# A change to a kernel

A Trainium2 kernel in raw Bass. Each change is traced through the code before it is run; then its result is given, and at the end why.

## The inputs

From the reference program:

~~~python
kernel_name = 'mk_decoder_postln_d2_seqx_r4_f53d2a'
~~~

The reference program's inputs, by name, type and shape:

~~~text
x: float32 [16, 128, 512]
ctx_2048: float32 [16, 128, 512]
pos_BxS2: int32 [16, 128]
itok_BxS_4096_4607: int32 [16, 128]
mask_BxS2_bk0: bool [16, 128]
L0_attn_A_log: float32 [512, 16]
L0_attn_x_proj_w: float32 [32, 512]
L0_attn_x_proj_b: float32 [32]
L0_attn_dt_proj_w: float32 [512, 512]
L0_attn_dt_proj_b: float32 [512]
L0_attn_out_proj_w: float32 [512, 512]
L0_attn_out_proj_b: float32 [512]
L0_xattn_Wq: float32 [2048, 512]
L0_xattn_Wk: float32 [512, 512]
L0_xattn_Wv: float32 [512, 512]
L0_xattn_Wo: float32 [512, 2048]
L0_xattn_q_norm_w: float32 [128]
L0_xattn_k_norm_w: float32 [128]
L0_ffn_W_g: float32 [2048, 512]
L0_ffn_W_u: float32 [2048, 512]
L0_ffn_W_d: float32 [512, 2048]
L1_attn_Wq: float32 [512, 512]
L1_attn_Wk: float32 [128, 512]
L1_attn_Wv: float32 [128, 512]
L1_attn_Wo: float32 [512, 512]
L1_xattn_norm_w: float32 [512]
L1_xattn_wq: float32 [512, 512]
L1_xattn_wk: float32 [512, 512]
L1_xattn_wv: float32 [512, 512]
L1_xattn_wo: float32 [512, 512]
L1_xattn_wg: float32 [512, 512]
L1_ffn_gate_w: float32 [64, 512]
L1_ffn_mask_up_w: float32 [8, 512, 8]
L1_ffn_gate_proj_w: float32 [8, 352, 512]
L1_ffn_up_proj_w: float32 [8, 352, 512]
L1_ffn_down_proj_w: float32 [8, 512, 352]
L1_ffn_inv_map: int32 [8, 8]
~~~

## The kernel

This version passes the check below. Parts that the changes do not touch are left out, as marked.

~~~python
import concourse.bass as bass
from concourse import mybir
from contextlib import ExitStack
F32 = mybir.dt.float32
BF16 = mybir.dt.bfloat16
I32 = mybir.dt.int32
U8 = mybir.dt.uint8
ALU = mybir.AluOpType
ACT = mybir.ActivationFunctionType
AX = mybir.AxisListType
P = 128
SEQS = 16
D = 512
KB = D // P
ROUND = 12582912.0
class Frame:
# ... lines 17 to 27 left out
    def sb(self, name, shape, dt, stack=None):
        return (stack or self.stack).enter_context(self.nc.sbuf_tensor(name, shape, dt))
    def ps(self, name, shape, dt, stack):
        return stack.enter_context(self.nc.psum_tensor(name, shape, dt))
# ... lines 32 to 40 left out
class Count:
    def __init__(self, frame, name, per=1):
        self.sem, self.per = frame.sem(name), per
    def at(self, s, n=None):
        return s * self.per + (self.per if n is None else n)
class WeightLoader:
    def __init__(self, fr, st, tag, width=2048, buffers=2):
        self.fr = fr
# ... lines 49 to 53 left out
    def add(self, dram, high, low, func=ACT.Copy):
# ... lines 55 to 58 left out
    def sync(self, sp, low_done, first=0, last=None):
# ... lines 60 to 64 left out
    def scalar(self, act, first=0, last=None):
        for c, (src, high, _, func) in list(enumerate(self.chunks))[first:last]:
            act.wait_ge(self.loaded[c % self.N], 16 * (c // self.N + 1))
            act.activation(high, self.stage[c % self.N][:, 0:src.shape[1]], func).then_inc(self.high_done, 1)
    def vector(self, eng, low_done, first=0, last=None):
        if first:
            eng.wait_ge(low_done, first)
        for c, (src, high, low, _) in list(enumerate(self.chunks))[first:last]:
            eng.wait_ge(self.high_done, c + 1)
            if low is None:
                eng.sem_inc(low_done, 1)
            else:
                eng.tensor_tensor(low, self.stage[c % self.N][:, 0:src.shape[1]], high,
                                  ALU.subtract).then_inc(low_done, 1)
# ... lines 79 to 104 left out
class LayerNorm:
    STEPS = 5
    def __init__(self, fr, st, tag, eps=1e-5):
        self.fr, self.eps = fr, eps
# ... lines 109 to 113 left out
        self.steps = Count(fr, f"{tag}_ln_steps", self.STEPS)
        self.power = Count(fr, f"{tag}_ln_power")
        self.passed = fr.sem(f"{tag}_ln_passed")
    def vector(self, dve, s, branch, branch_free, factor=None):
        X, c = self.fr.X[:, s, :], self.steps
        if factor is None:
            dve.tensor_tensor(self.r[:, :], branch, X, ALU.add).then_inc(c.sem, 1)
        else:
            dve.scalar_tensor_tensor(self.r[:, :], branch, factor, X, ALU.mult, ALU.add).then_inc(c.sem, 1)
        dve.wait_ge(c.sem, c.at(s, 1))
        dve.sem_inc(branch_free, 1)
        self.statistics(dve, s)
    def statistics(self, dve, s):
        c = self.steps
# ... lines 128 to 134 left out
    def vector_end(self, dve, s):
        dve.wait_ge(self.power.sem, self.power.at(s))
        dve.tensor_scalar(self.fr.X[:, s, :], self.r[:, :], self.mv[:, 0:1], self.rstd[:, 0:1],
                          ALU.subtract, ALU.mult).then_inc(self.steps.sem, 1)
        dve.wait_ge(self.steps.sem, self.steps.at(s, 5))
    def gpsimd(self, pool, s):
        pool.wait_ge(self.steps.sem, self.steps.at(s, 4))
        pool.tensor_tensor(self.rstd[:, :], self.ve[:, :], self.fr.neghalf[:, 0:1],
                           ALU.pow).then_inc(self.power.sem, 1)
class QuarterNorm:
    QS = SEQS // 4
    def __init__(self, fr, st, tag, eps=1e-5):
        self.fr, self.eps = fr, eps
# ... lines 148 to 156 left out
    def vector(self, dve, q):
        if q:
            dve.wait_ge(self.aggr.sem, self.aggr.at(q - 1))
        for s in range(self.QS):
            dve.bn_stats(self.stats[:, s, :], self.fr.X[:, self.QS * q + s, :]).then_inc(self.stat.sem, 1)
        if q:
            dve.wait_ge(self.normed.sem, self.normed.at(q - 1))
        dve.wait_ge(self.stat.sem, self.stat.at(q))
        dve.sem_inc(self.passed, 1)
        for s in range(self.QS):
            a = dve.bn_aggr(self.mv[:, s, :], self.stats[:, s, :])
        a.then_inc(self.aggr.sem, 1)
        dve.wait_ge(self.aggr.sem, self.aggr.at(q, 1))
        dve.tensor_scalar(self.ve[:, :], self.mv[:, :, 1], self.eps, None, ALU.add).then_inc(self.aggr.sem, 1)
    def gpsimd(self, pool, q):
        pool.wait_ge(self.aggr.sem, self.aggr.at(q))
        pool.tensor_tensor(self.rstd[:, :], self.ve[:, :], self.fr.neghalf[:, 0:self.QS], ALU.pow).then_inc(self.power.sem, 1)
    def vector_end(self, dve, q):
        dve.wait_ge(self.power.sem, self.power.at(q))
        for s in range(self.QS):
            X = self.fr.X[:, self.QS * q + s, :]
            dve.tensor_scalar(X, X, self.mv[:, s, 0:1], self.rstd[:, s:s + 1], ALU.subtract, ALU.mult).then_inc(self.normed.sem, 1)
class Quantizer:
    STEPS = 5
    def __init__(self, fr, st, tag, least=None):
        self.fr, self.least = fr, least
# ... lines 183 to 187 left out
        self.steps = Count(fr, f"{tag}_q_steps", 6)
        self.done = Count(fr, f"{tag}_q_done")
    def vector(self, dve, s, y, inverse):
        c = self.steps
        dve.tensor_reduce(self.amax[:, :], y, AX.X, ALU.max, apply_absolute_value=True).then_inc(c.sem, 1)
        dve.wait_ge(c.sem, c.at(s, 1))
        least = self.least if self.least is not None else 0.0
        dve.tensor_scalar(inverse, self.amax[:, :], least, 1.0 / 127.0, ALU.max, ALU.mult).then_inc(c.sem, 1)
        dve.wait_ge(c.sem, c.at(s, 2))
        dve.reciprocal(self.s[:, :], inverse).then_inc(c.sem, 1)
        dve.wait_ge(c.sem, c.at(s, 3))
        dve.tensor_scalar(self.t[:, :], y, self.s[:, 0:1], 127.0, ALU.mult, ALU.min).then_inc(c.sem, 1)
        dve.wait_ge(c.sem, c.at(s, 4))
        dve.tensor_scalar(self.t[:, :], self.t[:, :], -128.0, ROUND, ALU.max, ALU.add).then_inc(c.sem, 1)
    def scalar(self, act, s):
        act.wait_ge(self.steps.sem, self.steps.at(s, 5))
        act.activation(self.q[:, :], self.t[:, :], ACT.Copy, bias=-ROUND).then_inc(self.steps.sem, 1)
def stage_ffn(fr, w_g, w_u, w_d):
    nc = fr.nc
    H = w_g.shape[1] // KB
    CH = 4
    CW = H // CH
    with ExitStack() as st:
        sg = fr.sb("f_sg", [P, KB, H], BF16, st)
        su = fr.sb("f_su", [P, KB, H], BF16, st)
        sd = fr.sb("f_sd", [P, H // P, D], BF16, st)
        wl = WeightLoader(fr, st, "f", 2048, 4)
        wlow = fr.sem("f_wlow")
        wl.add(w_g, sg[:, :, :].rearrange("p k h -> p (k h)"), None, ACT.Sign)
        wl.add(w_u, su[:, :, :].rearrange("p k h -> p (k h)"), None, ACT.Sign)
        wl.add(w_d, sd[:, :, :].rearrange("p k h -> p (k h)"), None, ACT.Sign)
        nchunks = len(wl.chunks)
        ln = LayerNorm(fr, st, "f")
        qz = Quantizer(fr, st, "f")
        stats = fr.sb("f_stats", [P, 6], F32, st)
        mv = fr.sb("f_mv", [P, 2], F32, st)
        ve = fr.sb("f_ve", [P, 1], F32, st)
# ... lines 225 to 231 stand in the diff
        pTl = [fr.sb(f"f_pTl{j}", [P, CW], BF16, st) for j in range(2)]
        ps_g = [fr.ps(f"f_psg{j}", [P, CW], F32, st) for j in range(2)]
        ps_u = [fr.ps(f"f_psu{j}", [P, CW], F32, st) for j in range(2)]
# ... lines 235 to 240 stand in the diff
        qT_ready = Count(fr, "f_qTready")
        g_done = Count(fr, "f_gdone", CH)
        u_done = Count(fr, "f_udone", CH)
        silu_done = Count(fr, "f_silud", CH)
        prod_done = Count(fr, "f_prodd", CH)
        turned = Count(fr, "f_turned", CH)
        high = Count(fr, "f_high", CH)
        low = Count(fr, "f_low", CH)
        down = Count(fr, "f_down", CH)
        out_read = Count(fr, "f_outread")
        block = st.enter_context(nc.Block())
        @block.sync
        def _(sp):
# ... lines 254 to 288 stand in the diff
                j = c % 2
                dve.wait_ge(high.sem, high.at(s, c + 1))
                dve.tensor_tensor(pTl[j][:, :], ps_t[j][:, :], pTh[j][:, :], ALU.subtract).then_inc(low.sem, 1)
# ... lines 292 to 345 stand in the diff
            def turn_q(s):
                pe.wait_ge(qz.steps.sem, qz.steps.at(s, 6))
# ... lines 348 to 354 stand in the diff
                    if first:
# ... lines 356 to 362 stand in the diff
                j = c % 2
                pe.wait_ge(prod_done.sem, prod_done.at(s, c + 1))
                for k in range(KB):
                    mm = pe.transpose(ps_t[j][:, k * P:(k + 1) * P], prod[j][:, k * P:(k + 1) * P], fr.ident[:, :])
                mm.then_inc(turned.sem, 1)
            def project(s, c, first):
                j = c % 2
                pe.wait_ge(low.sem, low.at(s, c + 1))
                if c == 0 and first:
                    pe.wait_ge(wl.high_done, nchunks)
                if c == 0 and not first:
                    pe.wait_ge(out_read.sem, out_read.at(s - 1))
                for k in range(KB):
                    for n, part in enumerate((pTh[j], pTl[j])):
# ... lines 377 to 396 stand in the diff
def stage_moe(fr, w_router, w_groups, inv_map, expert_id, part_mask, out):
    nc = fr.nc
    G, E = 8, 64
    GE = E // G
    IB = 3
    I = IB * P
    R = 3 * GE
    WCOLS = 2 * KB * I + IB * D + KB * R
    T = SEQS * P
    TQ = 4
    TW = T // TQ
    with ExitStack() as st:
        ln = QuarterNorm(fr, st, "m")
        router = fr.sb("m_router", [P, KB, E], F32, st)
        invf = fr.sb("m_invf", [E, E], F32, st)
        invi = fr.sb("m_invi", [E, E], I32, st)
        wrap = fr.sb("m_wrap", [E, E], F32, st)
        eid = fr.sb("m_eid", [E, 1], F32, st)
        pick = fr.sb("m_pick", [E, E], F32, st)
        pmask = fr.sb("m_pmask", [R, 2], F32, st)
        stage = fr.sb("m_stage", [P, WCOLS], F32, st)
        wh = [fr.sb(f"m_wh{j}", [P, WCOLS], BF16, st) for j in range(2)]
        wlo = [fr.sb(f"m_wl{j}", [P, WCOLS], BF16, st) for j in range(2)]
        xs = [fr.sb(f"m_xs{j}", [P, D], F32, st) for j in range(2)]
        xTf = [fr.sb(f"m_xTf{j}", [P, KB, P], F32, st) for j in range(2)]
        xTh = fr.sb("m_xTh", [P, KB, T], BF16, st)
        xTl = fr.sb("m_xTl", [P, KB, T], BF16, st)
# ... lines 424 to 442 left out
        bank = [fr.ps(f"m_bank{j}", [P, 512], F32, st) for j in range(8)]
        ps_g, ps_u, ps_d, ps_m = bank[0:2], bank[2:4], bank[4:6], bank[6:8]
        def part(buf, kind):
            n, size = {"gate": (0, KB * I), "up": (KB * I, KB * I), "down": (2 * KB * I, IB * D),
# ... lines 447 to 475 left out
        prod_done = Count(fr, "m_prodd", TQ * IB)
# ... lines 477 to 485 left out
        def _(sp):
# ... lines 487 to 491 left out
            with sp.Fori(1, G) as g:
# ... lines 493 to 500 left out
        def _(pool):
# ... lines 502 to 511 left out
            def groups(g, j, last=False):
                for q in range(TQ):
                    for b in range(IB):
                        n = IB * q + b
                        pool.wait_ge(prod_done.sem, prod_done.at(g, n + 1))
# ... lines 517 to 525 left out
            with pool.Fori(0, (SEQS - 2) // 2) as i:
# ... lines 527 to 534 left out
            with pool.Fori(0, (G - 2) // 2) as i:
# ... lines 536 to 540 left out
        def _(act):
            def x_high_slot(s, j):
                act.wait_ge(xTf_ready.sem, xTf_ready.at(s))
                act.activation(xTh[:, :, bass.ds(s * P, P)], bank[j][:, :].rearrange("p (k t) -> p k t", k=KB),
                               ACT.Copy).then_inc(xTh_ready.sem, 1)
            def w_high_part(g, j):
# ... lines 547 to 549 left out
                act.activation(wh[j][:, :], stage[:, :], ACT.Copy).then_inc(w_high.sem, 1)
            def group_rows(g, j):
                for h in range(2):
                    act.wait_ge(soft_turned.sem, soft_turned.at(g, h + 1))
                    act.activation(softT[j][:, h * 1024:(h + 1) * 1024],
                                   ps_m[h][0:R, :].bitcast(BF16), ACT.Copy).then_inc(softT_ready.sem, 1)
                for h in range(2):
                    act.wait_ge(moved.sem, moved.at(g, h + 1))
                    act.activation(move_h[:, h, :], ps_m[h][0:R, 0:I], ACT.Copy).then_inc(move_high.sem, 1)
            def groups(g, j, last=False):
                for q in range(TQ):
                    for b in range(IB):
# ... lines 562 to 564 left out
                        act.wait_ge(prod_done.sem, prod_done.at(g, n + 1))
                        act.activation(aTh[q % 2][:, b, :], prod[n % 2][:, :], ACT.Copy).then_inc(a_high.sem, 1)
# ... lines 567 to 570 left out
            with act.Fori(0, SEQS // 2) as i:
# ... lines 572 to 577 left out
            for q in range(4):
                act.activation(weT[:, q * 512:(q + 1) * 512], bank[q][0:E, :], ACT.Copy).then_inc(weT_ready, 1)
# ... lines 580 to 583 left out
            with act.Fori(0, (G - 2) // 2) as i:
# ... lines 585 to 588 left out
        def _(dve):
# ... lines 590 to 604 left out
            with dve.Fori(0, (SEQS - 2) // 2) as i:
# ... lines 606 to 688 left out
            def groups(g, j, first=False, last=False):
                for q in range(TQ):
                    for b in range(IB):
# ... lines 692 to 695 left out
                        dve.tensor_tensor(prod[n % 2][:, :], ps_u[n % 2][:, :], gated[n % 2][:, :],
                                          ALU.mult).then_inc(prod_done.sem, 1)
# ... lines 698 to 703 left out
                        if b == 0 and q >= 2 and last:
                            ln.vector_end(dve, q - 2)
# ... lines 706 to 713 left out
            with dve.Fori(0, (G - 2) // 2) as i:
# ... lines 715 to 717 left out
            ln.vector_end(dve, TQ - 2)
# ... lines 719 to 722 left out
            ln.vector_end(dve, TQ - 1)
        @block.tensor
        def _(pe):
# ... lines 726 to 739 left out
            def group_rows(g, j):
# ... lines 741 to 749 left out
                for h, kind in enumerate(("gate", "up")):
# ... lines 751 to 757 left out
            def up(g, q, b, j, first):
                n = IB * q + b
                if n == 0:
                    pe.wait_ge(move_ready.sem, move_ready.at(g))
                if not first or n >= 2:
                    pe.wait_ge(prod_done.sem, prod_done.at(g, n - 1))
                tok = slice(q * TW, (q + 1) * TW)
                for h, (ps, kind) in enumerate(((ps_g, "gate"), (ps_u, "up"))):
                    out = ps[n % 2][:, :]
                    cols = slice(b * P, (b + 1) * P)
                    pe.matmul(out, move[j][:, h, cols], softT[j][:, tok], start=True, stop=False)
                    for k in range(KB):
                        high, low = part(wh[j], kind)[:, k, cols], part(wlo[j], kind)[:, k, cols]
                        pe.matmul(out, high, xTh[:, k, tok], start=False, stop=False)
                        pe.matmul(out, high, xTl[:, k, tok], start=False, stop=False)
                        mm = pe.matmul(out, low, xTh[:, k, tok], start=False, stop=(k == KB - 1))
                mm.then_inc(up_done.sem, 1)
# ... lines 775 to 786 left out
            def groups(g, j, first=False, last=False):
                for q in range(TQ):
                    for b in range(IB):
                        up(g, q, b, j, first)
# ... lines 791 to 804 left out
            with pe.Fori(1, (SEQS - 2) // 2) as i:
# ... lines 806 to 825 left out
            with pe.Fori(0, (G - 2) // 2) as i:
# ... lines 827 to 831 left out
def rope_tables(fr, positions, freqs, norms, tables, wl, wlow):
# ... lines 833 to 838 left out
    with ExitStack() as st:
# ... lines 840 to 856 left out
        def _(sp):
# ... lines 858 to 860 left out
            for q in range(4):
                if q % 2 == 0:
                    wl.sync(sp, wlow, *((0, SPLIT[1]) if q == 0 else (SPLIT[1], None)))
# ... lines 864 to 869 left out
        def _(pool):
            wl.vector(pool, wlow, 0, SPLIT[0])
        @block.scalar
        def _(act):
            wl.scalar(act, 0, 6)
# ... lines 875 to 877 left out
            wl.scalar(act, 6)
        @block.vector
        def _(dve):
# ... lines 881 to 903 left out
            for q in range(4):
                if q == 2:
                    wl.vector(dve, wlow, SPLIT[0], SPLIT[2])
# ... lines 907 to 917 left out
            wl.vector(dve, wlow, SPLIT[2])
def stage_xattn(fr, positions, freqs, norms, ctxT, wq, wk, wv, wo, tables):
# ... lines 920 to 923 left out
    with ExitStack() as st:
# ... lines 925 to 928 left out
        with ExitStack() as prep:
            wl = WeightLoader(fr, prep, "a", 1024, 4)
            wlow = fr.sem("a_wlow")
            for src, h, l in ((wk, wkh, wkl), (wq, wqh, wql), (wv, wvh, wvl), (wo, woh, wol)):
                wl.add(src, h[:, :, :].rearrange("p k n -> p (k n)"), l[:, :, :].rearrange("p k n -> p (k n)"))
            rope_tables(fr, positions, freqs, norms, tables, wl, wlow)
        ln = LayerNorm(fr, st, "a")
# ... lines 936 to 961 left out
        ps_p = [fr.ps(f"a_psp{j}", [P, 512], F32, st) for j in range(2)]
        ps_s = fr.ps("a_pss", [P, 2, 512], F32, st)
        ps_t = [fr.ps(f"a_pst{j}", [P, 512], F32, st) for j in range(2)]
        ps_v = fr.ps("a_psv", [P, 512], F32, st)
        ps_o = fr.ps("a_pso", [P, 512], F32, st)
# ... lines 967 to 1001 left out
        def turns(turn, eng):
            turn(0, 0, first=True)
            with eng.Fori(0, (SEQS - 4) // 2) as i:
# ... lines 1005 to 1007 left out
            turn(SEQS - 2, 0, last_x=True)
            turn(SEQS - 1, 1, last=True, last_x=True)
        def late(s, k):
            return not isinstance(s, int) or s >= k
        @block.sync
        def _(sp):
# ... lines 1014 to 1025 left out
            with sp.Fori(1, SEQS // 2) as i:
# ... lines 1027 to 1030 left out
        def _(pool):
# ... lines 1032 to 1059 left out
            def turn(s, p, first=False, last=False, last_x=False):
                for g in range(4):
                    if not last:
                        front(s + 1, g, 1 - p)
                    if g == 0 and not last_x:
                        x_copy(s + 2)
                    if g == 1 and not last_x:
                        c_low_part(s + 2, p)
                    if g == 1 and not first:
                        ln.gpsimd(pool, s - 1)
# ... lines 1070 to 1078 left out
        def _(act):
            def x_high_part(n, j):
                act.wait_ge(x_turned.sem, x_turned.at(n))
                act.activation(xTh[j][:, :, :].rearrange("p k t -> p (k t)"), ps_o[:, :], ACT.Copy).then_inc(x_high.sem, 1)
            def c_high_part(n, j):
# ... lines 1084 to 1086 left out
                act.activation(cTh[j][:, :, :].rearrange("p k t -> p (k t)"), cf[:, :], ACT.Copy).then_inc(c_high.sem, 1)
            def turned_high(n, g, j):
                if g == 0:
                    return
                for c in (2 * g - 2, 2 * g - 1):
                    act.wait_ge(turned.sem, turned.at(n, c + 1))
                    src = ps_t[c % 2][:, :]
                    if c < QC:
                        act.activation(kTh[j][:, :, c * P:(c + 1) * P], src.rearrange("p (h t) -> p h t", h=4),
                                       ACT.Copy).then_inc(t_high.sem, 1)
                    else:
                        act.activation(qTh[:, 4 * (c - QC):4 * (c - QC) + 4, :].rearrange("p h t -> p (h t)"), src,
                                       ACT.Copy).then_inc(t_high.sem, 1)
            def chunks(n, g, j):
                for c in (2 * g, 2 * g + 1):
# ... lines 1102 to 1106 left out
                    else:
                        act.activation(vh[j][:, c - 6, :], ps_p[c % 2][:, :], ACT.Copy).then_inc(v_high.sem, 1)
# ... lines 1109 to 1117 left out
            def attn_high(s, g):
# ... lines 1119 to 1121 left out
                act.activation(aTh[:, 4 * g:4 * g + 4, :].rearrange("p h t -> p (h t)"), ps_v[:, :], ACT.Copy).then_inc(a_high.sem, 1)
            def prob_high(s, g):
                for k in range(2):
                    act.wait_ge(p_turned.sem, p_turned.at(s, 2 * g + k + 1))
                    act.activation(pTh[:, k, :], ps_t[k][:, :], ACT.Copy).then_inc(p_high.sem, 1)
            def turn(s, p, first=False, last=False, last_x=False):
                for g in range(4):
                    exponentials(s, g, p)
                    if g:
                        attn_high(s, g - 1)
                    elif not first:
                        attn_high(s - 1, 3)
                    if not last:
                        turned_high(s + 1, g, 1 - p)
                        chunks(s + 1, g, 1 - p)
                    if g == 1 and not last_x:
                        c_high_part(s + 2, p)
                    if g == 3 and not last_x:
                        x_high_part(s + 2, p)
                    prob_high(s, g)
# ... lines 1142 to 1151 left out
        def _(dve):
# ... lines 1153 to 1225 left out
            def end(s):
                dve.wait_ge(out_done.sem, out_done.at(s))
                ln.vector(dve, s, ps_o[:, :], out_read.sem)
                ln.vector_end(dve, s)
            def turn(s, p, first=False, last=False, last_x=False):
                for g in range(4):
                    maxima(s, g, p)
                    normalize(s, g)
                    if g:
                        attn_low(s, g - 1)
                    elif not first:
                        attn_low(s - 1, 3)
                    if not last:
                        turned_low(s + 1, g, 1 - p)
                        chunks(s + 1, g, 1 - p)
                    if g == 1 and not first:
                        end(s - 1)
                    if g == 3 and not last_x:
                        x_low_part(s + 2, p)
                    prob_low(s, g)
# ... lines 1246 to 1254 left out
        def _(pe):
# ... lines 1256 to 1329 left out
            def turn(s, p, first=False, last=False, last_x=False):
                for g in range(4):
                    scores(s, g, p)
                    if g == 1 and not first:
                        project(s - 1)
                    if g:
                        values(s, g - 1, p)
                    elif not first:
                        values(s - 1, 3, 1 - p)
                    low_of = t_low.at(s) if first and g == 0 else None
                    if not last:
                        turn_chunks(s + 1, g, 1 - p)
                        if g:
                            low_of = t_low.at(s + 1, 2 * g)
                        chunks(s + 1, g, 1 - p)
                    if g == 3 and not last_x:
                        turn_x(s + 2, p)
                    turn_probs(s, g, low_of)
# ... lines 1348 to 1355 left out
def late(s, k):
    return not isinstance(s, int) or s >= k
# ... lines 1358 to 1363 left out
def pipeline(turn, eng):
    turn(0, 0, first=True)
    with eng.Fori(0, (SEQS - 4) // 2) as i:
        turn(2 * i + 1, 1)
        turn(2 * i + 2, 0)
    turn(SEQS - 3, 1)
    turn(SEQS - 2, 0, last_x=True)
    turn(SEQS - 1, 1, last=True, last_x=True)
class HeadCore:
    GH, HW = 4, 32
    def __init__(self, fr, st, tag, key_groups, scale):
        self.fr, self.KG, self.SCALE = fr, key_groups, scale
        sb, ps = fr.sb, fr.ps
# ... lines 1377 to 1390 left out
        self.ps_s = [ps(f"{tag}_pss{j}", [P, 512], F32, st) for j in range(2)]
        self.ps_t = [ps(f"{tag}_pst{j}", [P, 512], F32, st) for j in range(2)]
        self.ps_v = ps(f"{tag}_psv", [P, 512], F32, st)
# ... lines 1394 to 1419 left out
        mm = three(pe, out, (self.qTh[p][:, g, :], self.qTl[p][:, g, :]),
                   (self.kdh[p][:, k, :, :].rearrange("p h t -> p (h t)"),
                    self.kdl[p][:, k, :, :].rearrange("p h t -> p (h t)")), False, True)
# ... lines 1423 to 1453 left out
    def high_part(self, act, s, g):
# ... lines 1455 to 1457 left out
        act.activation(self.pTh[g % 2][:, :, :].rearrange("p h t -> p (h t)"), self.ps_t[g % 2][:, :],
                       ACT.Copy).then_inc(self.high.sem, 1)
# ... lines 1460 to 1482 left out
def stage_bitattn(fr, w_q, w_k, w_v, w_o, rope, causal):
    nc = fr.nc
    NQ, NK = 512, 128
    with ExitStack() as st:
        ln = LayerNorm(fr, st, "b")
# ... lines 1488 to 1502 left out
        inv = fr.sb("b_inv", [P, 2], F32, st)
# ... lines 1504 to 1512 left out
        ps_q = fr.ps("b_psq", [P, 512], F32, st)
        ps_k = fr.ps("b_psk", [P, 512], F32, st)
        ps_x = fr.ps("b_psx", [P, 512], F32, st)
# ... lines 1516 to 1528 left out
        q_turned = Count(fr, "b_qturned")
# ... lines 1530 to 1545 left out
        def _(pool):
# ... lines 1547 to 1552 left out
            def turn(s, p, first=False, last=False, last_x=False):
                if not last:
                    rotate(s + 1)
                if not first:
                    ln.gpsimd(pool, s - 1)
            rotate(0)
            pipeline(turn, pool)
            ln.gpsimd(pool, SEQS - 1)
        @block.scalar
        def _(act):
            for n, (a, size) in enumerate(zip(starts, sizes)):
                act.wait_ge(prep, 9 + 2 * n + 2)
                act.activation(Wi[:, a:a + size], W[:, a:a + size], ACT.Copy, bias=-ROUND).then_inc(wdone, 1)
            def copy_x(n, j):
                act.wait_ge(x_turned.sem, x_turned.at(n))
                act.activation(xT[j][:, :, :].rearrange("p k t -> p (k t)"), ps_x[:, 0:256].bitcast(BF16), ACT.Copy).then_inc(xT_ready.sem, 1)
            def values(n, j):
                act.wait_ge(k_mul.sem, k_mul.at(n))
                act.activation(core.vh[j][:, :], ps_k[:, NK:2 * NK], ACT.Copy, scale=sc[j][:, 2:3]).then_inc(v_high.sem, 1)
            def turned_high(n, j):
                act.wait_ge(q_turned.sem, q_turned.at(n))
                act.activation(core.qTh[j][:, :, :].rearrange("p g t -> p (g t)"), ps_x[:, :], ACT.Copy).then_inc(q_high.sem, 1)
                act.wait_ge(k_turned.sem, k_turned.at(n))
                act.wait_ge(core.diag.sem, 4)
                for g in range(4):
                    rows = slice(32 * g, 32 * g + 32)
                    a = act.activation(core.kdh[j][rows, 0, g, :], ps_k[rows, 0:P], ACT.Copy)
                a.then_inc(k_high.sem, 1)
            def turn(s, p, first=False, last=False, last_x=False):
                for g in range(4):
                    core.high_part(act, s, g)
                    if g < 3 or not last:
                        core.exponentials(act, *following(s, g, p))
                    if g == 0:
                        if not first:
                            qo.scalar(act, s - 1)
                        if not last:
                            values(s + 1, 1 - p)
                    if g == 1 and not first:
                        act.wait_ge(o_turned.sem, o_turned.at(s - 1))
                        act.activation(oT[:, :, :].rearrange("p k t -> p (k t)"), ps_x[:, 0:256].bitcast(BF16), ACT.Copy).then_inc(oT_ready.sem, 1)
                    if g == 2:
                        if not last:
                            turned_high(s + 1, 1 - p)
                        if not last_x:
                            qx.scalar(act, s + 2)
                    if g == 3 and not last_x:
                        copy_x(s + 2, p)
# ... lines 1601 to 1606 left out
            pipeline(turn, act)
            qo.scalar(act, SEQS - 1)
            act.wait_ge(o_turned.sem, o_turned.at(SEQS - 1))
            act.activation(oT[:, :, :].rearrange("p k t -> p (k t)"), ps_x[:, 0:256].bitcast(BF16), ACT.Copy).then_inc(oT_ready.sem, 1)
        @block.vector
        def _(dve):
# ... lines 1613 to 1622 left out
            for k, size in enumerate(sizes):
                ins = dve.tensor_scalar(sw[:, k:k + 1], ps_q[:, k:k + 1], 1.0 / (size * P), 1e-5, ALU.mult, ALU.add)
# ... lines 1625 to 1634 left out
            def quantize_x(k, j):
                if late(k, 1):
                    dve.wait_ge(qx.steps.sem, qx.steps.at(k - 1))
                if late(k, 2):
                    dve.wait_ge(scaled.sem, scaled.at(k - 2))
                qx.vector(dve, k, fr.X[:, k, :], inv[:, j:j + 1])
            def rotate(k, j):
                dve.wait_ge(qx.steps.sem, qx.steps.at(k, 2))
                if late(k, 2):
                    dve.wait_ge(core.v_ready.sem, core.v_ready.at(k - 2))
                dve.tensor_scalar(sc[j][:, :], sw[:, :], inv[:, j:j + 1], None, ALU.mult).then_inc(scaled.sem, 1)
                dve.wait_ge(scaled.sem, scaled.at(k))
                for src, m, r, heads, col, part, done, turned in (
                        (ps_q, qm, qr, 16, 0, 1, q_mul, q_turned), (ps_k, km, kr, 4, 1, 2, k_mul, k_turned)):
# ... lines 1649 to 1671 left out
            def output(s, p):
                core.divide(dve, s, p)
                dve.wait_ge(core.o_ready.sem, core.o_ready.at(s))
                if late(s, 1):
                    dve.wait_ge(qo.steps.sem, qo.steps.at(s - 1))
                    dve.wait_ge(oscaled.sem, oscaled.at(s - 1))
                qo.vector(dve, s, core.o[:, :], invo[:, :])
            def end(s):
                if late(s, 1):
                    dve.wait_ge(ln.steps.sem, ln.steps.at(s - 1))
# ... lines 1682 to 1684 left out
                ln.vector(dve, s, ps_q[:, :], out_read.sem, osc[:, 0:1])
                ln.vector_end(dve, s)
            def turn(s, p, first=False, last=False, last_x=False):
                for g in range(4):
                    if g < 3 or not last:
                        core.maxima(dve, *following(s, g, p)[:2])
                    if g == 0:
                        if not first:
                            output(s - 1, 1 - p)
                        if not last:
                            rotate(s + 1, 1 - p)
                            values(s + 1, 1 - p)
                    if g == 1 and not last_x:
                        quantize_x(s + 2, p)
                    if g == 2 and not last:
                        turned_low(s + 1, 1 - p)
                    if g == 2 and not first:
                        end(s - 1)
                    core.low_part(dve, s, g)
# ... lines 1704 to 1709 left out
            pipeline(turn, dve)
# ... lines 1711 to 1713 left out
        def _(pe):
            def turn_x(n):
                pe.wait_ge(qx.steps.sem, qx.steps.at(n))
# ... lines 1717 to 1724 left out
            def project(n, j):
# ... lines 1726 to 1730 left out
                for k in range(KB):
                    mm = pe.matmul(ps_q[:, :], xT[j][:, k, :], wq[:, k, :], start=(k == 0), stop=(k == KB - 1))
# ... lines 1733 to 1739 left out
            def turn_rows(n):
# ... lines 1741 to 1747 left out
                mm.then_inc(q_turned.sem, 1)
# ... lines 1749 to 1751 left out
            def turn_output(s):
                pe.wait_ge(qo.steps.sem, qo.steps.at(s))
# ... lines 1754 to 1758 left out
            def branch(s):
                pe.wait_ge(oT_ready.sem, oT_ready.at(s))
                pe.wait_ge(q_mul.sem, min(s + 3, SEQS) if isinstance(s, int) else q_mul.at(s + 2))
                for k in range(KB):
                    mm = pe.matmul(ps_q[:, :], oT[:, k, :], wo[:, k, :], start=(k == 0), stop=(k == KB - 1))
# ... lines 1764 to 1766 left out
            def turn(s, p, first=False, last=False, last_x=False):
                for g in range(4):
                    if g < 3 or not last:
                        core.scores(pe, *following(s, g, p), causal_mask)
                    core.turn_probs(pe, s, g)
                    if g:
                        core.values(pe, s, g - 1, p)
                    elif not first:
                        core.values(pe, s - 1, 3, 1 - p)
                    if g == 0 and not last:
                        project(s + 1, 1 - p)
                    if g == 1 and not first:
                        turn_output(s - 1)
                    if g == 2 and not last:
                        turn_rows(s + 1)
                    if g == 2 and not first:
                        branch(s - 1)
                    if g == 3 and not last_x:
                        turn_x(s + 2)
            pe.wait_ge(prep, 6)
            pe.matmul(ps_q[:, 0:4], ones[:, :], wsum[:, :], start=True, stop=True).then_inc(wtotal, 1)
# ... lines 1788 to 1793 left out
            pipeline(turn, pe)
# ... lines 1795 to 1797 left out
def stage_memory(fr, ctxT, w_q, w_k, w_v, w_o, w_g, norm, mask_row, mask_col):
    nc = fr.nc
    EPS = 1e-6
    with ExitStack() as st:
        ln = LayerNorm(fr, st, "c")
        core = HeadCore(fr, st, "c", 4, 1.0)
        weights = {}
        wl = WeightLoader(fr, st, "c", 1024, 4)
        wlow = fr.sem("c_wlow")
        for n, src in (("k", w_k), ("v", w_v), ("q", w_q), ("g", w_g), ("o", w_o)):
            h, l = (fr.sb(f"c_w{n}{x}", [P, KB, D], BF16, st) for x in "hl")
            weights[n] = (h, l)
            wl.add(src, h[:, :, :].rearrange("p k n -> p (k n)"), l[:, :, :].rearrange("p k n -> p (k n)"))
        nchunks = len(wl.chunks)
# ... lines 1812 to 1832 left out
        gate = [fr.sb(f"c_gate{j}", [P, D], F32, st) for j in range(2)]
# ... lines 1834 to 1836 left out
        ps_p = [fr.ps(f"c_psp{j}", [P, 512], F32, st) for j in range(2)]
        ps_x = fr.ps("c_psx", [P, 512], F32, st)
# ... lines 1839 to 1858 left out
        q_turned = Count(fr, "c_qturned")
# ... lines 1860 to 1870 left out
        def _(sp):
            for dst, src in ((mrow_i[:, :], mask_row), (mcol_i[:, :], mask_col), (normw[:, :], norm)):
                sp.dma_start(dst, src).then_inc(loaded, 16)
            wl.sync(sp, wlow)
# ... lines 1875 to 1880 left out
            with sp.Fori(1, SEQS) as s:
                context(s)
        @block.gpsimd
        def _(pool):
# ... lines 1885 to 1900 left out
            def turn(s, p, first=False, last=False, last_x=False):
                if not last_x:
                    context_low(s + 2, p)
                    norm_power(s + 2)
                if not first:
                    ln.gpsimd(pool, s - 1)
                if not last_x:
                    mask(s + 2, p)
# ... lines 1909 to 1913 left out
            pipeline(turn, pool)
            ln.gpsimd(pool, SEQS - 1)
        @block.scalar
        def _(act):
            wl.scalar(act)
            def context_high(n, j):
# ... lines 1920 to 1922 left out
                act.activation(cTh[j][:, :], cf[:, :], ACT.Copy).then_inc(c_high.sem, 1)
# ... lines 1924 to 1928 left out
            def high(dst, src, before, at, done):
                act.wait_ge(before.sem, before.at(at))
                act.activation(dst, src, ACT.Copy).then_inc(done.sem, 1)
            def values(n, j):
                act.wait_ge(proj.sem, proj.at(n, 2))
                act.wait_ge(mcur_ready.sem, mcur_ready.at(n))
                act.activation(core.vh[j][:, :], ps_p[1][:, :], ACT.Copy, scale=mv[j][:, 0:1]).then_inc(v_high.sem, 1)
            def keys(n, j):
# ... lines 1937 to 1939 left out
                act.activation(krow[:, :], ps_p[0][:, :], ACT.Copy).then_inc(k_row.sem, 1)
                values(n, j)
            def queries(n, j):
                act.wait_ge(proj.sem, proj.at(n, 3))
                if late(n, 1):
                    act.wait_ge(q_turned.sem, q_turned.at(n - 1))
                act.activation(qrow[:, :], ps_p[0][:, :], ACT.Copy, scale=HeadCore.HW ** -0.5).then_inc(q_row.sem, 1)
            def gates(n, j):
# ... lines 1948 to 1950 left out
                act.activation(gate[j][:, :], ps_p[1][:, :], ACT.Tanh, scale=0.5).then_inc(g_tanh.sem, 1)
            def keys_high(n, j):
                act.wait_ge(k_turned.sem, k_turned.at(n))
                act.wait_ge(core.diag.sem, 5)
                for h in range(4):
                    rows = slice(32 * h, 32 * h + 32)
                    a = act.activation(core.kdh[j][rows, :, h, :], ps_x[rows, :].rearrange("p (c t) -> p c t", c=4), ACT.Copy)
                a.then_inc(k_high.sem, 1)
            def turn(s, p, first=False, last=False, last_x=False):
                for g in range(4):
# ... lines 1961 to 1963 left out
                    if g == 0:
                        if not last:
                            keys(s + 1, 1 - p)
                        if not last_x:
# ... lines 1968 to 1974 left out
                    if g == 2 and not last:
                        high(core.qTh[1 - p][:, :, :].rearrange("p g t -> p (g t)"), ps_x[:, :], q_turned, s + 1, q_high)
                        gates(s + 1, 1 - p)
                    if g == 3 and not last_x:
# ... lines 1979 to 1988 left out
            high(core.qTh[0][:, :, :].rearrange("p g t -> p (g t)"), ps_x[:, :], q_turned, 0, q_high)
            core.exponentials(act, 0, 0, 0)
            pipeline(turn, act)
            high(oTh[:, :], ps_x[:, :], o_turned, SEQS - 1, o_high)
        @block.vector
        def _(dve):
# ... lines 1995 to 1997 left out
            wl.vector(dve, wlow)
# ... lines 1999 to 2022 left out
            def end(s, p):
# ... lines 2024 to 2027 left out
                dve.scalar_tensor_tensor(gated[:, :], gate[p][:, :], 1.0, ps_p[0][:, :], ALU.add, ALU.mult).then_inc(out_gated.sem, 1)
                dve.wait_ge(out_gated.sem, out_gated.at(s))
                ln.vector(dve, s, gated[:, :], out_free.sem, 0.5)
                ln.vector_end(dve, s)
            def turn(s, p, first=False, last=False, last_x=False):
                for g in range(4):
                    if g < 3 or not last:
                        core.maxima(dve, *following(s, g, p)[:2])
                    if g == 0:
# ... lines 2037 to 2040 left out
                        if not last_x:
# ... lines 2042 to 2053 left out
                    if g == 2 and not last_x:
                        norm_apply(s + 2)
                    if g == 3 and not last_x:
# ... lines 2057 to 2069 left out
            pipeline(turn, dve)
# ... lines 2071 to 2074 left out
        def _(pe):
            def product(out, a, w, done):
                for k in range(KB):
                    cols = slice(k * P, (k + 1) * P)
                    mm = three(pe, out, (a[0][:, cols], a[1][:, cols]), (w[0][:, k, :], w[1][:, k, :]), k == 0, k == KB - 1)
                mm.then_inc(done.sem, 1)
# ... lines 2081 to 2084 left out
            def keys_values(n, j):
# ... lines 2086 to 2088 left out
                product(ps_p[0][:, :], (cTh[j], cTl[j]), weights["k"], proj)
                product(ps_p[1][:, :], (cTh[j], cTl[j]), weights["v"], proj)
            def queries(n, j):
# ... lines 2092 to 2095 left out
                product(ps_p[0][:, :], (nTh[j], nTl[j]), weights["q"], proj)
            def gates(n, j):
                pe.wait_ge(core.v_ready.sem, core.v_ready.at(n))
                product(ps_p[1][:, :], (nTh[j], nTl[j]), weights["g"], proj)
# ... lines 2100 to 2106 left out
            def turn_queries(n):
                pe.wait_ge(q_row.sem, q_row.at(n))
                pe.wait_ge(core.k_ready.sem, core.k_ready.at(n))
                turn_rows(qrow, q_turned)
# ... lines 2111 to 2121 left out
            def branch(s):
# ... lines 2123 to 2125 left out
                product(ps_p[0][:, :], (oTh, oTl), weights["o"], out_done)
            def mask(out, j):
                pe.matmul(out, one[:, :], mcur[j][:, :, :].rearrange("p h t -> p (h t)"), start=True, stop=False)
            def turn(s, p, first=False, last=False, last_x=False):
                for g in range(4):
# ... lines 2131 to 2151 left out
                    if g == 3 and not last_x:
                        turn_norm(s + 2)
            pe.wait_ge(wl.high_done, nchunks)
            pe.wait_ge(wlow, nchunks)
# ... lines 2156 to 2165 left out
            pipeline(turn, pe)
# ... lines 2167 to 2169 left out
def stage_ssm(fr, xT, w_dt, b_dt, w_x, b_x, w_out, b_out, a_log, bc_dram):
    nc = fr.nc
    N = a_log.shape[1] // KB
    TQ, QS = 4, 4
    TW = QS * P
    WS = 4
    with ExitStack() as st:
        wl = WeightLoader(fr, st, "s", 1024)
        wlow = fr.sem("s_wlow")
# ... lines 2179 to 2181 left out
        for src, (h, l) in ((w_dt, wdt), (w_x, wx), (w_out, wout)):
            wl.add(src, h[:, :, :].rearrange("p k n -> p (k n)"), l[:, :, :].rearrange("p k n -> p (k n)"))
        nchunks = len(wl.chunks)
# ... lines 2185 to 2201 left out
        ln = QuarterNorm(fr, st, "s")
# ... lines 2203 to 2231 left out
        def steps(eng, q, first, last, step):
# ... lines 2233 to 2308 left out
        def _(act):
            act.wait_ge(loaded, 64)
            act.activation(nega[:, :, :], nega[:, :, :], ACT.Exp).then_inc(exp_a, 1)
            def x_high_part(q):
# ... lines 2313 to 2315 left out
                act.activation(xh[:, :, :], xf[q % 2][:, :, :], ACT.Copy).then_inc(x_high.sem, 1)
# ... lines 2317 to 2335 left out
            def y_high_part(q):
# ... lines 2337 to 2339 left out
                for m in range(KB):
                    act.activation(yh[:, m, :], ps_y[m][:, :], ACT.Copy).then_inc(y_high.sem, 1)
# ... lines 2342 to 2433 left out
        def _(pe):
            def project_bc(q):
                pe.wait_ge(x_low.sem, x_low.at(q))
                if q == 0:
                    pe.wait_ge(wl.high_done, nchunks)
                    pe.wait_ge(wlow, nchunks)
# ... lines 2440 to 2491 left out
def layout(inputs):
# ... lines 2493 to 2540 left out
    IP = 3 * P
    groups = []
    for g in range(G):
        gate, up = np.zeros((2, IP, D), np.float32)
# ... lines 2545 to 2571 left out
        fr = Frame(nc, stack)
# ... lines 2573 to 2591 left out
~~~

## The check

Each version is built for the chip and then run in the instruction-level simulator with its race detector on. The run must end, and the outputs must be finite and agree with the reference within bounds. A version can fail by a data race, a semaphore race, a deadlock, NaN or inf, wrong values, a read of memory that it has not written, or a refusal by the build. The simulator fills memory that was never written with NaN and refuses most reads of bytes that still belong to an earlier tile.

## Change 1, to the kernel above

~~~diff
--- before.py
+++ after.py
@@ -225,7 +225,8 @@
         rstd = fr.sb("f_rstd", [P, 1], F32, st)
         y = fr.sb("f_y", [P, D], F32, st)
         inv = fr.sb("f_inv", [P, 2], F32, st)
-        qT = fr.sb("f_qT", [P, KB, P], BF16, st)
+        new_inv = fr.sb("f_newinv", [P, 1], F32, st)
+        qT = [fr.sb(f"f_qT{j}", [P, KB, P], BF16, st) for j in range(2)]
         silu = [fr.sb(f"f_silu{j}", [P, CW], F32, st) for j in range(2)]
         prod = [fr.sb(f"f_prod{j}", [P, CW], F32, st) for j in range(2)]
         pTh = [fr.sb(f"f_pTh{j}", [P, CW], BF16, st) for j in range(2)]
@@ -235,6 +236,7 @@
         ps_q = fr.ps("f_psq", [P, D], BF16, st)
         ps_t = [fr.ps(f"f_pst{j}", [P, CW], F32, st) for j in range(2)]
         ps_o = fr.ps("f_pso", [P, D], F32, st)
+        inv_ready = Count(fr, "f_inv")
         pre = Count(fr, "f_pre", 4)
         pre_power = Count(fr, "f_prepow")
         q_turned = Count(fr, "f_qturned")
@@ -254,35 +256,48 @@
             wl.sync(sp, wlow)
         @block.gpsimd
         def _(pool):
-            wl.vector(pool, wlow)
             def pre_norm(s):
                 pool.wait_ge(pre.sem, pre.at(s, 3))
                 pool.tensor_tensor(rstd[:, :], ve[:, :], fr.neghalf[:, 0:1], ALU.pow).then_inc(pre_power.sem, 1)
+            def turn(s, p, first=False, last=False, last_x=False):
+                if not last_x:
+                    pre_norm(s + 2)
+                if not first:
+                    ln.gpsimd(pool, s - 1)
             pre_norm(0)
+            wl.vector(pool, wlow)
             pre_norm(1)
-            with pool.Fori(0, SEQS - 2) as s:
-                ln.gpsimd(pool, s)
-                pre_norm(s + 2)
-            ln.gpsimd(pool, SEQS - 2)
+            pipeline(turn, pool)
             ln.gpsimd(pool, SEQS - 1)
         @block.vector
         def _(dve):
-            def quantize(s, slot):
+            def pre_statistics(s):
                 dve.bn_stats(stats[:, :], fr.X[:, s, :]).then_inc(pre.sem, 1)
                 dve.wait_ge(pre.sem, pre.at(s, 1))
                 dve.sem_inc(ln.passed, 1)
                 dve.bn_aggr(mv[:, :], stats[:, :]).then_inc(pre.sem, 1)
                 dve.wait_ge(pre.sem, pre.at(s, 2))
                 dve.tensor_scalar(ve[:, :], mv[:, 1:2], 1e-8, None, ALU.add).then_inc(pre.sem, 1)
+            def quantize(s):
                 dve.wait_ge(pre_power.sem, pre_power.at(s))
                 dve.tensor_scalar(y[:, :], fr.X[:, s, :], mv[:, 0:1], rstd[:, 0:1],
                                   ALU.subtract, ALU.mult).then_inc(pre.sem, 1)
                 dve.wait_ge(pre.sem, pre.at(s, 4))
-                qz.vector(dve, s, y[:, :], inv[:, slot:slot + 1])
+                if late(s, 1):
+                    dve.wait_ge(qz.steps.sem, qz.steps.at(s - 1))
+                    dve.wait_ge(inv_ready.sem, inv_ready.at(s - 1))
+                qz.vector(dve, s, y[:, :], new_inv[:, :])
+            def take_inverse(s, slot):
+                dve.wait_ge(qz.steps.sem, qz.steps.at(s, 3))
+                if late(s, 2):
+                    dve.wait_ge(prod_done.sem, prod_done.at(s - 2))
+                dve.tensor_copy(inv[:, slot:slot + 1], new_inv[:, :]).then_inc(inv_ready.sem, 1)
             def product(s, c, slot):
                 j = c % 2
                 dve.wait_ge(silu_done.sem, silu_done.at(s, c + 1))
                 dve.wait_ge(u_done.sem, u_done.at(s, c + 1))
+                if c == 0:
+                    dve.wait_ge(inv_ready.sem, inv_ready.at(s))
                 dve.scalar_tensor_tensor(prod[j][:, :], ps_u[j][:, :], inv[:, slot:slot + 1],
                                          silu[j][:, :], ALU.mult, ALU.mult).then_inc(prod_done.sem, 1)
             def low_part(s, c):
@@ -292,54 +307,63 @@
             def end(s):
                 dve.wait_ge(down.sem, down.at(s))
                 ln.vector(dve, s, ps_o[:, :], out_read.sem)
-                ln.vector_end(dve, s)
-            def turn(s, slot, first=False, last=False):
+            def turn(s, p, first=False, last=False, last_x=False):
                 for c in range(CH):
-                    product(s, c, slot)
+                    product(s, c, p)
                     if not first or c >= 1:
                         low_part(*((s, c - 1) if c else (s - 1, CH - 1)))
+                    if c == 0 and not last_x:
+                        pre_statistics(s + 2)
                     if c == 1 and not first:
                         end(s - 1)
-                    if c == 1 and not last:
-                        quantize(s + 1, 1 - slot)
-            quantize(0, 0)
-            turn(0, 0, first=True)
-            with dve.Fori(0, (SEQS - 2) // 2) as i:
-                turn(2 * i + 1, 1)
-                turn(2 * i + 2, 0)
-            turn(SEQS - 1, 1, last=True)
+                    if c == 2 and not first:
+                        ln.vector_end(dve, s - 1)
+                    if c == 2 and not last_x:
+                        quantize(s + 2)
+                    if c == 3 and not last_x:
+                        take_inverse(s + 2, p)
+            for s in range(2):
+                pre_statistics(s)
+                quantize(s)
+                take_inverse(s, s)
+            pipeline(turn, dve)
             low_part(SEQS - 1, CH - 1)
             end(SEQS - 1)
+            ln.vector_end(dve, SEQS - 1)
         @block.scalar
         def _(act):
-            wl.scalar(act)
-            def copy_q(s):
+            def copy_q(s, j):
                 act.wait_ge(q_turned.sem, q_turned.at(s))
-                act.activation(qT[:, :, :].rearrange("p k t -> p (k t)"), ps_q[:, :], ACT.Copy).then_inc(qT_ready.sem, 1)
+                act.activation(qT[j][:, :, :].rearrange("p k t -> p (k t)"), ps_q[:, :], ACT.Copy).then_inc(qT_ready.sem, 1)
             def gate(s, c, slot):
                 j = c % 2
                 act.wait_ge(g_done.sem, g_done.at(s, c + 1))
+                if c == 0:
+                    act.wait_ge(inv_ready.sem, inv_ready.at(s))
                 act.activation(silu[j][:, :], ps_g[j][:, :], ACT.Silu, scale=inv[:, slot:slot + 1]).then_inc(silu_done.sem, 1)
             def high_part(s, c):
                 j = c % 2
                 act.wait_ge(turned.sem, turned.at(s, c + 1))
                 act.activation(pTh[j][:, :], ps_t[j][:, :], ACT.Copy).then_inc(high.sem, 1)
-            def turn(s, slot, first=False, last=False):
+            def integers(s):
+                if late(s, 1):
+                    act.wait_ge(q_turned.sem, q_turned.at(s - 1))
+                qz.scalar(act, s)
+            def turn(s, p, first=False, last=False, last_x=False):
                 for c in range(CH):
-                    gate(s, c, slot)
+                    gate(s, c, p)
                     if not first or c >= 1:
                         high_part(*((s, c - 1) if c else (s - 1, CH - 1)))
-                    if c == 1 and not last:
-                        qz.scalar(act, s + 1)
-                if not last:
-                    copy_q(s + 1)
-            qz.scalar(act, 0)
-            copy_q(0)
-            turn(0, 0, first=True)
-            with act.Fori(0, (SEQS - 2) // 2) as i:
-                turn(2 * i + 1, 1)
-                turn(2 * i + 2, 0)
-            turn(SEQS - 1, 1, last=True)
+                    if c == 2 and not last:
+                        copy_q(s + 1, 1 - p)
+                    if c == 3 and not last_x:
+                        integers(s + 2)
+            wl.scalar(act, 0, 2 * nchunks // 3)
+            integers(0)
+            copy_q(0, 0)
+            integers(1)
+            wl.scalar(act, 2 * nchunks // 3)
+            pipeline(turn, act)
             high_part(SEQS - 1, CH - 1)
         @block.tensor
         def _(pe):
@@ -348,7 +372,7 @@
                 for k in range(KB):
                     mm = pe.transpose(ps_q[:, k * P:(k + 1) * P], qz.q[:, k * P:(k + 1) * P], fr.identb[:, :])
                 mm.then_inc(q_turned.sem, 1)
-            def up(s, c, first):
+            def up(s, c, p, first):
                 j = c % 2
                 if c == 0:
                     pe.wait_ge(qT_ready.sem, qT_ready.at(s))
@@ -356,7 +380,7 @@
                         pe.wait_ge(wl.high_done, 2 * nchunks // 3)
                 for w, ps, done in ((sg, ps_g[j], g_done), (su, ps_u[j], u_done)):
                     for k in range(KB):
-                        mm = pe.matmul(ps[:, :], qT[:, k, :], w[:, k, c * CW:(c + 1) * CW],
+                        mm = pe.matmul(ps[:, :], qT[p][:, k, :], w[:, k, c * CW:(c + 1) * CW],
                                        start=(k == 0), stop=(k == KB - 1))
                     mm.then_inc(done.sem, 1)
             def turn_product(s, c):
@@ -377,20 +401,17 @@
                         mm = pe.matmul(ps_o[:, :], part[:, k * P:(k + 1) * P], sd[:, c * KB + k, :],
                                        start=(c == 0 and k == 0 and n == 0), stop=(c == CH - 1 and k == KB - 1 and n == 1))
                 mm.then_inc(down.sem, 1)
-            def turn(s, first=False, last=False):
+            def turn(s, p, first=False, last=False, last_x=False):
                 for c in range(CH):
-                    up(s, c, first)
+                    up(s, c, p, first)
                     if not first or c >= 2:
                         project(*((s, c - 2, first) if c >= 2 else (s - 1, c + 2, False)))
                     if not first or c >= 1:
                         turn_product(*((s, c - 1) if c else (s - 1, CH - 1)))
-                if not last:
-                    turn_q(s + 1)
+                    if c == 1 and not last:
+                        turn_q(s + 1)
             turn_q(0)
-            turn(0, first=True)
-            with pe.Fori(0, (SEQS - 2)) as i:
-                turn(i + 1)
-            turn(SEQS - 1, last=True)
+            pipeline(turn, pe)
             project(SEQS - 1, CH - 2, False)
             turn_product(SEQS - 1, CH - 1)
             project(SEQS - 1, CH - 1, False)
~~~

### Trace

1. Hunks in order.
 - Allocations: adds `new_inv` [P,1] F32 and makes `qT` two [P, KB, P] BF16 buffers.
 - Semaphores: adds `inv_ready`, per = 1.
 - gpsimd: `pre_norm(0)` goes before `wl.vector(pool, wlow)`, `pre_norm(1)` stays after it, and the loop becomes `pipeline(turn, pool)`.
 - vector: `quantize` splits into `pre_statistics`, `quantize` and `take_inverse`. Touches `pre`, `pre_power`, `qz.steps`, `inv_ready`, `prod_done`, `inv` and `new_inv`.
 - vector turn: works two sequences ahead, and `ln.vector_end` moves to c == 2.
 - scalar: `wl.scalar` splits at `2 * nchunks // 3`, with `integers(0)`, `copy_q(0, 0)` and `integers(1)` between the parts.
 - tensor: `up` takes `p` and reads `qT[p]`; `turn_q(s + 1)` moves to c == 1.

2. New names and space. `late` and `pipeline` are module-level functions printed above. `pipeline` gives turn 0 with p = 0, then `Fori(0, 6)` for turns 1 to 12, then 13 (p = 1), 14 (p = 0, last_x) and 15 (p = 1, last). Parity matches s % 2. Growth is 4 bytes for `new_inv` and 4·128·2 = 1024 bytes for the second `qT` per partition, with padding small. No PSUM tensor is added. `dve.tensor_copy(inv[:, slot:slot + 1], new_inv[:, :])` is an fp32 SBUF copy on VectorE, which is legal.

3. Is the `pre` count in order? Each s gives three increments in `pre_statistics` and one in `quantize`, all on DVE. For s = 0 they are 1..4, for s = 1 they are 5..8. In turn 0, `pre_statistics(2)` gives 9, 10, 11 at c == 0 and `quantize(2)` gives 12 at c == 2. `pre.at(2, 3)` = 11 and `pre.at(2, 4)` = 12 agree. `mv` is rewritten by `bn_aggr` of s + 1 only after `dve.wait_ge(pre.sem, pre.at(s, 4))` has closed its last read; `ve` and `rstd` are covered by `pre_power` and that same wait.

4. Is `inv` overwritten while in use? `take_inverse(2, 0)` in turn 0 waits `prod_done.at(0)` = 4, so product (0, 3) is complete. That product waited `silu_done.at(0, 4)`, so every gate that reads slot 0 is complete as well. In turn 13, `take_inverse(15, 1)` waits `prod_done.at(13)` = 56. The readers at c == 0 wait `inv_ready.at(s)`. The slot is safe.

5. Are `new_inv`, `t` and `q` safe? `quantize(s)` waits `qz.steps.at(s - 1)` = 6s, so ACT has read `t`, and `inv_ready.at(s - 1)` = s, so the copy out of `new_inv` is done. `integers(s)` waits `q_turned.at(s - 1)` before rewriting `qz.q`. These hold wherever they are reached. They also add a prologue dependence: `quantize(1)` on DVE needs ACT's step 6 of sequence 0.

6. Prologue by hand, ACT. Its queue is
 `wl.scalar(act, 0, 2 * nchunks // 3)`, `integers(0)`, `copy_q(0, 0)`, `integers(1)`, `wl.scalar(act, 2 * nchunks // 3)`.
 There are three weights, `w_g`, `w_u`, `w_d`, so nchunks is at least 3 if each add makes at least one chunk. Write n for nchunks. After the first part `high_done` is 2n//3, which is less than n for any positive n. The chunk-splitting body is left out, but nothing here needs its exact count.

7. Prologue, gpsimd. `pre_norm(0)` waits `pre.at(0, 3)` = 3, which DVE supplies, and raises `pre_power` to 1. Next is `wl.vector(pool, wlow)` with first = 0 and last = None, so it covers all n chunks. For each c it runs `eng.wait_ge(self.high_done, c + 1)`; since `low is None` it then does `eng.sem_inc(low_done, 1)`. The wait comes before the branch on `low`, so it applies to every chunk. At c = 2n//3 the pool waits for `high_done` >= 2n//3 + 1. Only after the whole loop does `pre_norm(1)` follow.

8. Prologue, DVE. Sequence 0: `pre_statistics(0)`, then `quantize(0)` with `pre_power.at(0)` = 1 met, then `qz.vector` brings `qz.steps` to 5, then `take_inverse(0, 0)` sets `inv_ready` to 1. Sequence 1: `pre_statistics(1)` gives `pre` = 7. `quantize(1)` starts with `dve.wait_ge(pre_power.sem, pre_power.at(1))`, that is 2. The only increment of `pre_power` is in `pre_norm` on the pool, and the second comes from `pre_norm(1)`, behind the whole weight loop.

9. Does ACT's early work finish? The first part of `wl.scalar` can drain: the pool releases chunk c once `high_done` reaches c + 1, so SP can refill the four stages. `integers(0)` waits `qz.steps` >= 5, met, and makes it 6. PE's `turn_q(0)` waits 6 and raises `q_turned` to 1, so `copy_q(0, 0)` runs. `integers(1)` first waits `q_turned.at(0)` = 1, met. Then `qz.scalar(act, 1)` waits `qz.steps.at(1, 5)` = 11.

10. Can `qz.steps` reach 11? It stands at 6. Steps 7 to 11 come only from `qz.vector` inside `quantize(1)`, which is behind `pre_power` >= 2. That closes a cycle:
 - ACT at `integers(1)` waits on DVE's quantizer steps for sequence 1;
 - DVE waits on the pool's `pre_norm(1)`;
 - the pool waits in `wl.vector` for `high_done` >= 2n//3 + 1;
 - that increment is in ACT's second `wl.scalar`, queued after `integers(1)`.
 Each queue is taken in program order, and the Trainium skill's PSUM page calls the ScalarE, VectorE and GpSimdE queues strict FIFO. Nothing can step past.

11. Could another increment break the cycle? `high_done` is raised only by `WeightLoader.scalar` in the printed code, and this stage's only user of it is ACT. The earlier version called `wl.scalar(act)` whole before any quantizer work, so the pool could finish first. Moving only `pre_norm(0)` ahead of `wl.vector` leaves `pre_norm(1)` on the wrong side of the new ACT split.

12. Remaining places, briefly. PE's `up(s, c, p, first)` reads `qT[p]` after `qT_ready.at(s)`. `copy_q(s + 1, 1 - p)` at c == 2 rewrites the buffer of turn s - 1, whose gates, each after `g_done`, precede it on ACT. The `su` matmuls of chunk 3 of s - 1 are earlier in PE order than `turn_q(s + 1)`, whose completion that copy waits for, and matmuls complete in program order. `ps_q` is rewritten by `turn_q(s + 1)` at c == 1 of turn s, after `up(s, 0)` waited `qT_ready.at(s)`, so its copy was done. `ln.vector_end(dve, s - 1)` waits for a pool power that follows `pre_norm(s + 2)`, itself fed by `pre_statistics(s + 2)` at c == 0, so the steady state does not block.

13. Weighing. Buffers and counts in the steady state close. The prologue cycle is independent of timing and of chunk count, and it is met before turn 0 of this stage. No race was found ahead of it. The forecast is a deadlock among ACT, DVE and the pool in the `stage_ffn` prologue.

Verdict before the run: it deadlocks (chance of passing: 2 in 100).

### Result

The version deadlocked.

~~~text
DeadlockException: Deadlock detected!
simulate(): machine quiescent with 43 timeline(s) still parked — deadlock:
  core 0 I-7642: parked on SemWait { wait: SyncWait { sync_type: semaphore, id: 112, ant_name: Some("f_whigh"), wait_mode: sem_ge_imm, wait_value: Some(9), wait_reg: None }, receive_overhead_ns: 8 }
  core 0 I-7731: parked on SemWait { wait: SyncWait { sync_type: semaphore, id: 121, ant_name: Some("f_prepow"), wait_mode: sem_ge_imm, wait_value: Some(2), wait_reg: None }, receive_overhead_ns: 7 }
  core 0 I-8201: parked on SemWait { wait: SyncWait { sync_type: semaphore, id: 117, ant_name: Some("f_q_steps"), wait_mode: sem_ge_imm, wait_value: Some(11), wait_reg: None }, receive_overhead_ns: 8 }
  core 0 I-8409: parked on SemWait { wait: SyncWait { sync_type: semaphore, id: 127, ant_name: Some("f_prodd"), wait_mode: sem_ge_imm, wait_value: Some(1), wait_reg: None }, receive_overhead_ns: 29 }
[cut]
~~~

## Trying a fix

Step 10 found it: `f_whigh` 9 parks the pool, `f_prepow` 2 DVE, `f_q_steps` 11 ACT; `f_prodd` 1 parks PE as a consequence. The message is cut. `pre_norm(1)` must precede the pool's weight loop, since its own input needs no ACT work, and the ACT split stays.

~~~diff
--- before.py
+++ after.py
@@ -266,6 +266,6 @@
                     ln.gpsimd(pool, s - 1)
             pre_norm(0)
+            pre_norm(1)
             wl.vector(pool, wlow)
-            pre_norm(1)
             pipeline(turn, pool)
             ln.gpsimd(pool, SEQS - 1)
~~~

DVE reaches `pre` = 7 without ACT, so the pool finishes `pre_norm(1)` and then releases weight chunks. ACT drains its first part, `integers(0)` gives step 6, `quantize(1)` gives 11, and ACT continues to its second part. `rstd` is rewritten only after `pre` passes 4, so its reader is done. No count or space changes. The remaining risk is a fault in the two-ahead pipeline, or in left-out lines, that the deadlock hid. Chance of passing: 90 in 100.

The patched version passed the check.

The run confirms that the program ends and agrees with the reference under the simulator; the patched version was not run on a chip. The patch cures the fault and keeps the two-ahead pipeline and the ACT split. The "must" above is too strict: `pre_norm(1)` has to come before the pool's wait for the first chunk of ACT's second part, and splitting the pool's loop there would also break the cycle. It gives up one overlap: the pool releases its first weight chunk only after DVE's statistics of sequence 1. No other printed place needs the same mending.

## Why change 1 failed

The deciding rule is that each queue meets its waits in program order, and `wl.vector` waits for every chunk even where `low is None`. Before the change the same order of `wl.vector` and `pre_norm(1)` was harmless, because `wl.scalar(act)` ran whole before any quantizer work. A chip would hang too, since the Trainium skill's page on debugging hangs names unsatisfiable semaphore waits as a cause; that was not run.

The trace in hindsight. The forecast was right. Step 10 decided it, on the queue orders set out in steps 6 to 9, and those steps hold.

Step 9's "so SP can refill the four stages" rested on the left-out body of `sync`. The pool's parked wait supports it, since the pool had got past the first eight chunks. The failing run does not test the steady-state arguments of steps 4, 5 and 12, but the patched version keeps those lines unchanged and passed.

To carry over. When a loop on one engine is split around new work, list what the other engines must supply for that work, and check that none of it is queued behind a wait for the second part of the split.
